# A change to a kernel

A Trainium2 kernel in raw Bass. Each change is traced through the code before it is run; then its result is given, and at the end why.

## The inputs

From the reference program:

~~~python
kernel_name = 'mk_seq_preln_d1_jaxref_r8_f2b9a6'
_drawn_inputs = setup_inputs
def setup_inputs(seed: int=0):
    np.random.seed(seed)
    _w = jnp.asarray
    def _L0_attn_setup():
        import jax, jax.numpy as jnp
        import numpy as np
        D_MODEL = 256
        N_HEADS = 16
        N_KV = 4
        GROUP = N_HEADS // N_KV
        D_K = D_MODEL // N_HEADS
        D_V = D_MODEL // N_KV
        THETA = 10000.0
        Q_DIM = N_HEADS * D_K
        K_DIM = N_KV * D_K
        V_DIM = N_KV * D_V
        def _apply_rope(t, sin, cos):
            half = t.shape[-1] // 2
            x1, x2 = (t[..., :half], t[..., half:])
            rot = jnp.concatenate([-x2, x1], axis=-1)
            return t * cos + rot * sin
        key = jax.random.key(seed)
        k1, k2, k3 = jax.random.split(key, 3)
        x = jax.random.normal(k1, (2, 256, D_MODEL), dtype=jnp.float32)
        W_attn = jax.random.normal(k2, (D_MODEL, Q_DIM + K_DIM + V_DIM), dtype=jnp.float32) * 0.02
        W_out = jax.random.normal(k3, (N_HEADS * D_V, D_MODEL), dtype=jnp.float32) * 0.02
        b_out = jnp.zeros((D_MODEL,), dtype=jnp.float32)
        return {'x': x, 'W_attn': W_attn, 'W_out': W_out, 'b_out': b_out}
    _L0_attn_in = _L0_attn_setup()
    def _L0_ffn_setup():
        import jax, jax.numpy as jnp
        import numpy as np
        EPS = 1e-08
        def _quantize(w):
            gamma = jnp.mean(jnp.abs(w))
            return jnp.clip(jnp.round(w / (gamma + EPS)), -1.0, 1.0)
        def _bitlinear(x, w):
            return jnp.matmul(x, _quantize(w).T)
        key = jax.random.key(seed)
        k1, k2, k3, k4 = jax.random.split(key, 4)
        d, h = (256, 704)
        x = jax.random.normal(k1, (4, 256, d), dtype=jnp.float32)
        w1 = jax.random.normal(k2, (h, d), dtype=jnp.float32)
        w2 = jax.random.normal(k3, (h, d), dtype=jnp.float32)
        w3 = jax.random.normal(k4, (d, h), dtype=jnp.float32)
        return {'x': x, 'w1': w1, 'w2': w2, 'w3': w3}
    _L0_ffn_in = _L0_ffn_setup()
    _d = {'L0_attn_x': _L0_attn_in['x'], 'L0_attn_W_attn': _L0_attn_in['W_attn'], 'L0_attn_W_out': _L0_attn_in['W_out'], 'L0_attn_b_out': _L0_attn_in['b_out'], 'L0_ffn_w1': _L0_ffn_in['w1'], 'L0_ffn_w2': _L0_ffn_in['w2'], 'L0_ffn_w3': _L0_ffn_in['w3']}
    _x0 = _d['L0_attn_x']
    _d['L0_attn_x'] = jax.random.normal(jax.random.fold_in(jax.random.key(seed), 1), (1, 2048, 256), dtype=_x0.dtype)
    del _x0
    return _d
def setup_inputs(seed=0):
    import zlib
    import numpy as np
    out = dict(_drawn_inputs(seed))
    spreads = {'L0_attn_b_out': (0.0, 0.304)}
    factors = {'L0_attn_W_attn': 6.77, 'L0_attn_W_out': 7.555}
    for name, (base, spread) in spreads.items():
        noise = np.random.default_rng([zlib.crc32(name.encode()), seed]).standard_normal(out[name].shape)
        drawn = base * np.exp(spread * noise) if base else spread * noise
        out[name] = jnp.asarray(drawn.astype(out[name].dtype))
    for name, factor in factors.items():
        out[name] = (out[name] * factor).astype(out[name].dtype)
    return out
~~~

## The kernel

This version passes the check below. Parts that the changes do not touch are left out, as marked.

~~~python
import concourse.bass as bass
from concourse import mybir
from contextlib import ExitStack
import numpy as np
fp32 = mybir.dt.float32
bf16 = mybir.dt.bfloat16
fp16 = mybir.dt.float16
u32 = mybir.dt.uint32
ALU = mybir.AluOpType
ACT = mybir.ActivationFunctionType
AX = mybir.AxisListType
L, D = 2048, 256
NH, NKV, DK, DV = 16, 4, 16, 64
HF = DK // 2
FF = 704
P = 128
NT = L // P
NC = L // 512
DC = D // P
NB = NH * NC
STEPS = NT // 2
KROWS = 6 * DK
MROW = KROWS
QROWS = KROWS + 4
SHIFT = 8.3125
VW = 130
POOLW = 736
FCH = [(i * P, min(P, FF - i * P)) for i in range((FF + P - 1) // P)]
OC = NH * DV // P
AHEAD = 14
LASTW = 512
ROUNDED = (3, 5)
NR = NC * 3
PSLOTS = 6
TERMS = [(0, 0), (0, 1), (1, 0), (1, 1), (0, 2), (2, 0)]
def layer(nc, x, w_qkv, w_out, b_out, w1t, w2t, w3t, cos_t, sin_t, ksin_t, ident, out):
    q_parts = nc.dram_tensor("q_parts", (3, NH, 2, HF, L), bf16, kind="Internal").ap()
    k_parts = nc.dram_tensor("k_parts", (3, NKV * DK, L), bf16, kind="Internal").ap()
    ctx = ExitStack()
    with ctx:
        def sb(name, shape, dt):
            return ctx.enter_context(nc.sbuf_tensor(name, shape, dt))
        def sem(name):
            return ctx.enter_context(nc.semaphore(name))
        QC = sb("QC", [P, NB, 512], bf16)
        KA = sb("KA", [P, NKV * L], bf16)
        VP = sb("VP", [P, NT, NKV, VW], fp16)
        PF = sb("PF", [P, 4, 1024], fp32)
        PR = sb("PR", [P, 4, 1024], fp16)
        PH = sb("PH", [P, 2, 1024], fp16)
        MX = sb("MX", [P, 4, 4], fp32)
        NM = sb("NM", [P, 4], fp32)
        R1 = sb("R1", [P, 4], fp32)
        MP = sb("MP", [P, 4, 4], bf16)
        EV = sb("EV", [P, 4, 129], fp32)
        CS = sb("CS", [P, 4, DV], fp32)
        RR = sb("RR", [P, 4], fp32)
        XS = sb("XS", [P, NT, D], fp32)
        WO = sb("WO", [P, 2, OC, D], fp16)
        WT = sb("WT", [P, 2 * DC * FF + len(FCH) * D], fp16)
        W1Q = WT[:, 0:DC * FF].rearrange("p (c n) -> p c n", c=DC)
        W2Q = WT[:, DC * FF:2 * DC * FF].rearrange("p (c n) -> p c n", c=DC)
        W3Q = WT[:, 2 * DC * FF:].rearrange("p (c n) -> p c n", c=len(FCH))
        PT = sb("PT", [P, PSLOTS, 3, 512], bf16)
        XNT = sb("XNT", [P, DC, L], fp32)
        ID = sb("ID", [P, P], fp32)
        IDB = sb("IDB", [P, P], bf16)
        IDH = sb("IDH", [P, P], fp16)
        ONES = sb("ONES", [P, P], fp32)
        BO = sb("BO", [P, D], fp32)
        ST = sb("ST", [P, NT, 6], fp32)
        MV = sb("MV", [P, NT, 2], fp32)
        RS = sb("RS", [P, 6, NT], fp32)
        WS = sb("WS", [P, 16], fp32)
        AM = sb("AM", [P, 2], fp32)
        YS = sb("YS", [P, 1], fp32)
        WC = sb("WC", [P, 8], fp32)
        SC = sb("SC", [P, 8], fp32)
        QCF = QC[:, :, :].rearrange("p b n -> p (b n)").bitcast(fp32)
        XN = PF[:, :, :].rearrange("p a b -> p (a b)").rearrange("p (t n) -> p t n", t=NT)
        VF = PF[:, :, :].rearrange("p a b -> p (a b)")
        COS = WO[:, :, :, :].rearrange("p w c n -> p (w c n)").bitcast(fp32)
        SIN = WT[:, 0:2 * L].bitcast(fp32)
        KSIN = QCF[:, 8192:10240]
        RT = QCF[:, 10240:15360].rearrange("p (s n) -> p s n", n=512)
        WQ = PR[:, :, :].rearrange("p a b -> p (a b)").bitcast(fp32)[:, 0:1280].rearrange("p (c n) -> p c n", c=DC)
        QF = QC[:, :, :].rearrange("p b n -> p (b n)").bitcast(fp16)\
            .rearrange("p (b w i e) -> p b w i e", b=NB, w=2, i=4)
        CT = KA[:, :].bitcast(fp16).rearrange("p (r i w c t) -> p r i w c t", r=2, i=2, w=2, c=OC)
        CTW = KA[:, :].bitcast(u32).rearrange("p (r i n) -> p r i n", r=2, i=2)
        WR = XNT[:, 1, :]
        X2 = PF[:, :, :].rearrange("p a b -> p (a b)").rearrange("p (t n) -> p t n", t=NT)
        T2H = PR[:, :, :].rearrange("p a b -> p (a b)").rearrange("p (c t) -> p c t", c=DC)
        T2L = XNT[:, 0, :].bitcast(fp16).rearrange("p (c t) -> p c t", c=DC)
        HP = QCF[:, 0:6144].bitcast(fp16).rearrange("p (r q f t) -> p r q f t", r=2, q=2, f=len(FCH))
        SG = QCF[:, 8192:9216].rearrange("p (r t) -> p r t", r=2)
        HD = QCF[:, 9216:11264].rearrange("p (r t) -> p r t", r=4)
        PHI = PF[:, :, :].rearrange("p a b -> p (a b)").bitcast(bf16)\
            .rearrange("p (a b two) -> p a b two", a=4, two=2)[:, :, :, 1]
        PTF = PT[:, :, :, :].rearrange("p a b c -> p (a b c)").bitcast(fp32)
        RW1, RW2, RW3 = PTF[:, 0:DC * FF], PTF[:, DC * FF:2 * DC * FF], \
            PTF[:, 2 * DC * FF:2 * DC * FF + len(FCH) * D]
        PS = ctx.enter_context(nc.psum_tensor("PS", [P, 8, 512], fp32))
        SCO = PS[:, 0:4, :]
        ACC = PS[:, 6:8, :].rearrange("p b (i n) -> p (b i) n", i=2)
        MT = PS[:, 4, :].bitcast(bf16)
        xin = [sem(f"xin{j}") for j in range(NC)]
        (wq_in, k_tab_in, q_tab_in, id_in, bo_in, wo_in) = map(sem, (
            "wq_in", "k_tab_in", "q_tab_in", "id_in", "bo_in", "wo_in"))
        rw_in = [sem(f"rw_in{i}") for i in range(3)]
        (ones_set, idb_set, cst_set) = map(sem, ("ones_set", "idb_set", "cst_set"))
        dch = sem("dch")
        (std_a, xn_ready, tr_ready, xnt_a, rw_zero) = map(sem, ("std_a", "xn_ready", "tr_ready", "xnt_a", "rw_zero"))
        (k_ready, q_ready, v_ready, v_sb, roped, hi_a, rem_p, mid_a, low_p) = map(sem, (
            "k_ready", "q_ready", "v_ready", "v_sb", "roped", "hi_a", "rem_p", "mid_a", "low_p"))
        parts_out = [sem(f"parts_out{i}") for i in range(PSLOTS)]
        q_in = [sem(f"q_in{j}") for j in range(NC + 1)]
        (k_in, k_ones, amax_d, aall_p, vscale, v_hi, vp_ready) = map(sem, (
            "k_in", "k_ones", "amax_d", "aall_p", "vscale", "v_hi", "vp_ready"))
        (wabs, wsum, wgam, w_tern) = map(sem, ("wabs", "wsum", "wgam", "w_tern"))
        s_ready = sem("s_ready")
        e_done = sem("e_done")
        x_ready = sem("x_ready")
        x_read = sem("x_read")
        nm_d = sem("nm_d")
        mt_ready = sem("mt_ready")
        m_rows = sem("m_rows")
        r_pool = sem("r_pool")
        r_dve = sem("r_dve")
        p_round = sem("p_round")
        pv_done = sem("pv_done")
        evac = sem("evac")
        rr_d = sem("rr_d")
        cs_p = sem("cs_p")
# ... lines 135 to 137 left out
        ctx_lo = sem("ctx_lo")
# ... lines 139 to 144 left out
        def kv_of(b):
            return b // (NB // NKV)
        def max_tiles(s):
            return [(1 if s < 1 else 2, (2 * s + AHEAD) % 16 + n) for n in range(2)]
        def high_part(s):
            return PH[:, ROUNDED.index(s) % 2, :] if s in ROUNDED else PHI[:, s % 4, :]
        def exponentials(eng, b, s):
            if s in ROUNDED:
                eng.wait_ge(p_round, len(ROUNDED) * b + ROUNDED.index(s) + 1)
            else:
                eng.wait_ge(e_done, 8 * b + s + 1)
        def rotated(i):
            return (None, i, 64) if i < NC else ((i - NC) % 2, (i - NC) // 2, P)
        def q_bank(j, half):
            return (6, 0, 2, 0)[j] + half
        def sent(i):
            before = [16 * (1 if n < NC else 3) for n in range(i % PSLOTS, i + 1, PSLOTS)]
            return parts_out[i % PSLOTS], sum(before)
        def v_part(h, at):
            return VP[:, h * NT // 2:(h + 1) * NT // 2, :, at:at + DV].rearrange("p t k e -> p (t k) e")
        def v_float(h):
            return VF[:, h * 2048:(h + 1) * 2048].rearrange("p (a e) -> p a e", e=DV)
        def context_half(eng, copy, done, words, m, i, hp):
            eng.wait_ge(ct_ready, m + 1)
            if m >= 2 and hp == 0:
                eng.wait_ge(y_ready, 2 * (m - 1))
            rows, banks = slice(64 * hp, 64 * hp + 64), PS[64 * i:64 * i + 64, 2 * hp:2 * hp + 2, :]
            if words:
                copy(CTW[rows, m % 2, i, :], banks.rearrange("p b n -> p (b n)").bitcast(u32)).then_inc(done, 1)
            else:
                copy(CT[rows, m % 2, i, :, :, :].rearrange("p w c t -> p (w c t)"),
                     banks.rearrange("p b n -> p (b n)").bitcast(fp16)).then_inc(done, 1)
        @block.sync
        def _(sp):
# ... lines 179 to 190 left out
            def send(i):
                half, j, _ = rotated(i)
                tok = slice(j * 512, (j + 1) * 512)
                sp.wait_ge(low_p, i + 1)
                if half is None:
                    sp.dma_start(k_parts[:, :, tok].rearrange("q r n -> r q n"), PT[0:64, i % PSLOTS, :, :]
                                 ).then_inc(parts_out[i % PSLOTS], 16)
                else:
                    for q in range(3):
                        sp.dma_start(q_parts[q, :, half, :, tok], PT[:, i % PSLOTS, q, :]
                                     ).then_inc(parts_out[i % PSLOTS], 16)
            def rows_of(g):
                return slice(DK * g, DK * (g + 1))
# ... lines 204 to 211 left out
            for j in range(NC):
                for i in range(NC + (2 * j + 1 if j else 0), min(NC + 2 * j + 3, NR)):
                    send(i)
                for i in (NC + 2 * j, NC + 2 * j + 1):
# ... lines 216 to 239 left out
        def _(pool):
# ... lines 241 to 246 left out
            def remainder(i):
                _, _, rows = rotated(i)
                pool.wait_ge(hi_a, i + 1)
                if i >= 3:
                    pool.wait_ge(low_p, i - 2)
                nc.gpsimd.tensor_tensor(RT[0:rows, 7 + i % 3, :], RT[0:rows, 4 + i % 3, :],
                                        PT[0:rows, i % PSLOTS, 0, :], ALU.subtract).then_inc(rem_p, 1)
            def low(i):
                _, _, rows = rotated(i)
                pool.wait_ge(mid_a, i + 1)
                nc.gpsimd.tensor_tensor(PT[0:rows, i % PSLOTS, 2, :], RT[0:rows, 7 + i % 3, :],
                                        PT[0:rows, i % PSLOTS, 1, :], ALU.subtract).then_inc(low_p, 1)
# ... lines 259 to 269 left out
            pool.wait_ge(rw_zero, 1)
            def pool_block(b, first=False, width=POOLW):
                for s in range(STEPS):
                    t = 8 * b + s
                    exponentials(pool, b, s)
                    if not (first and s < 4):
                        pool.wait_ge(pv_done, t - 3)
                    nc.gpsimd.tensor_tensor(PR[:, s % 4, 0:width], PF[:, s % 4, 0:width], high_part(s)[:, 0:width],
                                            ALU.subtract).then_inc(r_pool, 1)
                    if s == 3 and not first:
                        add_parts(b - 1)
            def add_parts(b):
                pool.wait_ge(evac, b + 1)
                nc.gpsimd.tensor_tensor(CS[:, :, :], EV[:, :, 0:DV], EV[:, :, DV + 1:129], ALU.add).then_inc(cs_p, 1)
            pool_block(0, first=True)
            with pool.Fori(1, NB - 2) as b:
                pool_block(b)
# ... lines 287 to 296 left out
        def _(act):
            def hi(i):
                _, _, rows = rotated(i)
                act.wait_ge(roped, i + 1)
                if i >= PSLOTS:
                    act.wait_ge(*sent(i - PSLOTS))
                nc.scalar.copy(PT[0:rows, i % PSLOTS, 0, :], RT[0:rows, 4 + i % 3, :]).then_inc(hi_a, 1)
            def mid(i):
                _, _, rows = rotated(i)
                act.wait_ge(rem_p, i + 1)
                nc.scalar.copy(PT[0:rows, i % PSLOTS, 1, :], RT[0:rows, 7 + i % 3, :]).then_inc(mid_a, 1)
            def v_out(n):
                act.wait_ge(v_ready, n + 1)
                nc.scalar.copy(VF[:, n * 512:(n + 1) * 512], PS[:, 6 + n % 2, :]).then_inc(v_sb, 1)
            def v_high(h):
                act.wait_ge(vscale, 1)
                nc.scalar.activation(v_part(h, 0), v_float(h), ACT.Copy, scale=SC[:, 5:6]).then_inc(v_hi, 1)
            def square_root(j, done):
                act.wait_ge(var_d, len(sqrts) + 1)
                nc.scalar.activation(RS[:, 1, 4 * j:4 * j + 4], RS[:, 0, 4 * j:4 * j + 4], ACT.Sqrt).then_inc(done, 1)
                sqrts.append(j)
# ... lines 318 to 334 left out
            def take_out(b):
                act.wait_ge(pv_done, 8 * b + 8)
                nc.scalar.copy(EV[:, :, :], ACC[:, :, 0:129]).then_inc(evac, 1)
            def max_rows(b):
                act.wait_ge(mt_ready, b + 1)
                nc.scalar.copy(QC[MROW:MROW + 4, bass.ds(b, 1), :].rearrange("p o n -> p (o n)"),
                               MT[MROW:MROW + 4, 0:512]).then_inc(m_rows, 1)
            def context_high(b):
                act.wait_ge(norm_d, b + 1)
                nc.scalar.copy(QF[:, bass.ds(b, 1), 0, :, :].rearrange("p o i e -> p (o i) e"),
                               CS[:, :, :]).then_inc(ctx_hi, 1)
            w_abs = (W1Q, W2Q, W3Q)
            def sum_abs(m):
                act.wait_ge(rw_in[m], 16 if m < 2 else 32)
                if m == 2:
                    act.wait_ge(rw_zero, 1)
                nc.scalar.activation(w_abs[m].rearrange("p c n -> p (c n)").bitcast(bf16), (RW1, RW2, RW3)[m],
                                     ACT.Abs, accum_out=WS[:, m:m + 1]).then_inc(wabs, 1)
            def act_block(b, first=False, ahead=2):
                for s in range(STEPS):
                    t = 8 * b + s
                    act.wait_ge(s_ready, t + 1)
                    if first and s in (0, 2):
                        act.wait_ge(vp_ready, 1 + s // 2)
                    if not (first and s < 4):
                        act.wait_ge(pv_done, t - 3)
                    nc.scalar.activation(PF[:, s % 4, :].rearrange("p (k n) -> p k n", k=2),
                                         SCO[:, 2 * (s % 2):2 * (s % 2) + 2, :], ACT.Exp).then_inc(e_done, 1)
                    if s in ROUNDED:
                        act.wait_ge(e_done, t + 1)
                        nc.scalar.copy(PH[:, ROUNDED.index(s) % 2, :], PF[:, s % 4, :]).then_inc(p_round, 1)
                    if s == 1 and not first:
                        take_out(b - 1)
                    if s == 6 and ahead >= 1:
                        max_rows(b + 1)
                    if s == 7 and not first:
                        context_high(b - 1)
                    if first and s in (3, 5, 7):
                        sum_abs((s - 3) // 2)
                    if s == 4 and ahead == 0:
                        act.wait_ge(wo_scale, 1)
                        nc.scalar.activation(WO[:, 0, :, :].rearrange("p c n -> p (c n)"), WR, ACT.Copy,
# ... lines 377 to 380 left out
            max_rows(0)
            act_block(0, first=True)
            with act.Fori(1, NB - 2) as b:
                act_block(b)
            act_block(NB - 2, ahead=1)
            act_block(NB - 1, ahead=0)
            take_out(NB - 1)
            def norm_high(j):
                for c in range(DC):
                    act.wait_ge(t2_ready, 2 * j + c + 1)
                    nc.scalar.copy(T2H[:, c, j * 512:(j + 1) * 512], PS[:, 6 + c, :]).then_inc(t2_hi, 1)
# ... lines 392 to 401 left out
            def hidden_hi(i):
                j, f = divmod(i, len(FCH))
                act.wait_ge(hid_d, i + 1)
                if j >= 2:
                    act.wait_ge(o_ready, 4 * (j - 1))
                rows = FCH[f][1]
                nc.scalar.copy(HP[0:rows, j % 2, 0, f, :], HD[0:rows, i % 4, :]).then_inc(hh_a, 1)
            NG = NC * len(FCH)
# ... lines 410 to 422 left out
        def _(dve):
            count = [0]
            def step(ins):
                ins.then_inc(dch, 1)
                count[0] += 1
                return count[0]
            def need(n):
                dve.wait_ge(dch, n)
            def rstd(j, std, n):
                r = [RS[:, k, 4 * j:4 * j + 4] for k in range(6)]
                nc.vector.tensor_scalar(r[0], MV[:, 4 * j:4 * j + 4, 1], 1e-5, None, ALU.add).then_inc(var_d, 1)
                dve.wait_ge(var_d, n)
                dve.wait_ge(std, j + 1)
                need(step(nc.vector.reciprocal(r[2], r[1])))
                need(step(nc.vector.tensor_tensor(r[3], r[2], r[2], ALU.mult)))
                need(step(nc.vector.tensor_tensor(r[4], r[3], r[0], ALU.mult)))
                need(step(nc.vector.tensor_scalar(r[3], r[4], -0.5, 1.5, ALU.mult, ALU.add)))
                need(step(nc.vector.tensor_tensor(r[5], r[2], r[3], ALU.mult)))
            def normalised(j, to, done):
                for n in range(4 * j, 4 * j + 4):
                    nc.vector.tensor_scalar(to[:, n, :], XS[:, n, :], MV[:, n, 0:1], RS[:, 5, n:n + 1],
                                            ALU.subtract, ALU.mult).then_inc(done, 1)
            def layer_norm(j):
                dve.wait_ge(xin[j], 16)
                for n in range(4 * j, 4 * j + 4):
                    at = step(nc.vector.bn_stats(ST[:, n, :], XS[:, n, :]))
                for n in range(4 * j, 4 * j + 4):
                    need(at - 3 + n - 4 * j)
                    last = step(nc.vector.bn_aggr(MV[:, n, :], ST[:, n, :]))
                need(last)
                rstd(j, std_a, j + 1)
                normalised(j, XN, xn_ready)
            def rope(i):
# ... lines 456 to 463 left out
                if half is None:
# ... lines 465 to 467 left out
                    need(step(nc.vector.tensor_tensor(RT[0:64, p2, :], kp[64:128, :], KSIN[64:128, tok], ALU.mult)))
                else:
                    dve.wait_ge(q_ready, j + 1)
                    qa, qb = PS[:, q_bank(j, half), :], PS[:, q_bank(j, 1 - half), :]
                    step(nc.vector.tensor_tensor(RT[:, p1, :], qa, COS[:, tok], ALU.mult))
                    need(step(nc.vector.tensor_tensor(RT[:, p2, :], qb, SIN[:, tok], ALU.mult)))
                nc.vector.tensor_tensor(RT[0:rows, 4 + i % 3, :], RT[0:rows, p1, :], RT[0:rows, p2, :],
                                        ALU.subtract if half == 0 else ALU.add).then_inc(roped, 1)
            layer_norm(0)
            dve.wait_ge(id_in, 16)
# ... lines 478 to 487 left out
            def largest_v(h):
                dve.wait_ge(v_sb, NC * (h + 1))
                return nc.vector.tensor_reduce(AM[:, h:h + 1], VF[:, h * 2048:(h + 1) * 2048], AX.X, ALU.max,
                                               apply_absolute_value=True)
# ... lines 492 to 494 left out
            def maximum(b, u):
                dve.wait_ge(x_ready, 16 * b + u + 1)
                if u == 0 and not (isinstance(b, int) and b == 0):
                    dve.wait_ge(nm_d, 5 * b - 4)
                nc.vector.tensor_reduce(MX[:, u // 4, u % 4:u % 4 + 1], PS[:, 4 + u % 2, :], AX.X,
                                        ALU.max).then_inc(x_read, 1)
            def split_max(b, k):
                if k == 0:
                    dve.wait_ge(x_read, 16 * b + 16)
                    ins = nc.vector.tensor_reduce(NM[:, :], MX[:, :, :], AX.X, ALU.max, negate=True)
                else:
                    dve.wait_ge(nm_d, 5 * b + k)
                    ins = (None,
                           lambda: nc.vector.tensor_copy(MP[:, :, 0], NM[:, :]),
                           lambda: nc.vector.tensor_tensor(R1[:, :], NM[:, :], MP[:, :, 0], ALU.subtract),
                           lambda: nc.vector.tensor_copy(MP[:, :, 1], R1[:, :]),
                           lambda: nc.vector.tensor_tensor(MP[:, :, 2], R1[:, :], MP[:, :, 1], ALU.subtract))[k]()
                ins.then_inc(nm_d, 1)
            def normalise(b, k):
                if k == 0:
                    dve.wait_ge(evac, b + 1)
                    nc.vector.reciprocal(RR[:, :], EV[:, :, DV]).then_inc(rr_d, 1)
                else:
                    dve.wait_ge(rr_d, b + 1)
                    dve.wait_ge(cs_p, b + 1)
                    rr = RR[:, :].rearrange("p (i o) -> p i o", o=1).to_broadcast([P, 4, DV])
                    nc.vector.tensor_tensor(CS[:, :, :], CS[:, :, :], rr, ALU.mult).then_inc(norm_d, 1)
            def context_low(b):
                dve.wait_ge(ctx_hi, b + 1)
                at = QF[:, bass.ds(b, 1), :, :, :]
                nc.vector.tensor_tensor(at[:, :, 1, :, :].rearrange("p o i e -> p (o i) e"), CS[:, :, :],
                                        at[:, :, 0, :, :].rearrange("p o i e -> p (o i) e"),
                                        ALU.subtract).then_inc(ctx_lo, 1)
            def ternary(i, k):
                raw, q = ((RW1, W1Q), (RW2, W2Q), (RW3, W3Q))[i]
                if k == 0:
                    need(step(nc.vector.tensor_scalar(raw, raw, WS[:, 12 + i:13 + i], -1.0, ALU.mult, ALU.max)))
                elif k == 1:
                    need(step(nc.vector.tensor_scalar(raw, raw, 1.0, 12582912.0, ALU.min, ALU.add)))
                else:
                    nc.vector.tensor_scalar(q.rearrange("p c n -> p (c n)"), raw, -12582912.0, None,
                                            ALU.add).then_inc(w_tern, 1)
            def weights(at):
                if at == 2:
                    dve.wait_ge(wsum, 1)
                    need(step(nc.vector.tensor_scalar(WS[:, 8:11], PS[:, 4, 256:259], 1.0 / (D * FF), 1e-8,
                                                      ALU.mult, ALU.add)))
                    nc.vector.reciprocal(WS[:, 12:15], WS[:, 8:11]).then_inc(wgam, 1)
                    dve.wait_ge(wgam, 1)
                if at in (4, 5):
                    dve.wait_ge(wo_in, 16)
                    need(step(nc.vector.tensor_reduce(AM[:, at - 4:at - 3], WR[:, (at - 4) * 1024:(at - 3) * 1024], AX.X,
                                                      ALU.max, apply_absolute_value=True)))
                if at == 5:
                    nc.vector.tensor_reduce(WC[:, 0:1], AM[:, :], AX.X, ALU.max).then_inc(wo_amax, 1)
                if at in (6, 7, 8):
                    ternary(0, at - 6)
                if at == 9:
                    dve.wait_ge(wo_all, 1)
                    power_of_two(WC, wo_scale)
                    dve.wait_ge(dch, count[0])
                    nc.vector.tensor_tensor(YS[:, :], WC[:, 6:7], SC[:, 6:7], ALU.mult).then_inc(wo_scale, 1)
                if at in (10, 11, 12):
                    ternary(1, at - 10)
                if at in (13, 14):
                    h = slice((at - 13) * OC // 2, (at - 12) * OC // 2)
                    dve.wait_ge(wo_hi, 1)
                    nc.vector.scalar_tensor_tensor(
                        out=WO[:, 1, h, :], in0=WR.rearrange("p (c n) -> p c n", c=OC)[:, h, :], scalar=WC[:, 5:6],
                        in1=WO[:, 0, h, :], op0=ALU.mult, op1=ALU.subtract).then_inc(wo_lo, 1)
            def dve_block(b, first=False, ahead=2):
                width = POOLW if ahead >= 2 else LASTW
                for s in range(STEPS):
                    t = 8 * b + s
                    exponentials(dve, b, s)
                    if not (first and s < 4):
                        dve.wait_ge(pv_done, t - 3)
                    nc.vector.tensor_tensor(PR[:, s % 4, width:], PF[:, s % 4, width:], high_part(s)[:, width:],
                                            ALU.subtract).then_inc(r_dve, 1)
                    if not first and s in (4, 5):
                        normalise(b - 1, s - 4)
                    for n, (d, u) in enumerate(max_tiles(s)):
                        if d <= ahead:
                            maximum(b + d, u)
                        if ahead >= 1 and 1 <= 2 * s + n <= 5:
                            split_max(b + 1, 2 * s + n - 1)
                    if s == STEPS - 1 and not first:
                        context_low(b - 1)
                    if ahead < 2:
                        weights(8 * (1 - ahead) + s)
            def power_of_two(c, done):
                need(step(nc.vector.tensor_scalar(c[:, 2:3].bitcast(u32), c[:, 1:2].bitcast(u32), 0x7f800000, None,
                                                  ALU.bitwise_and)))
                need(step(nc.vector.tensor_scalar(c[:, 3:4], c[:, 2:3], 2.0 ** -100, 2.0 ** 126, ALU.max, ALU.min)))
                need(step(nc.vector.reciprocal(c[:, 4:5], c[:, 3:4])))
                step(nc.vector.tensor_scalar(c[:, 6:7], c[:, 3:4], 2.0 ** -13, None, ALU.mult))
                nc.vector.tensor_scalar(c[:, 5:6], c[:, 4:5], 2.0 ** 13, None, ALU.mult).then_inc(done, 1)
            def v_low(h):
                dve.wait_ge(vscale, 1)
                dve.wait_ge(v_hi, h + 1)
                nc.vector.scalar_tensor_tensor(
                    out=v_part(h, DV + 1), in0=v_float(h), scalar=SC[:, 5:6], in1=v_part(h, 0),
                    op0=ALU.mult, op1=ALU.subtract).then_inc(vp_ready, 1)
            for u in range(16):
                maximum(0, u)
                if u == 0:
                    need(step(largest_v(1)))
                    nc.vector.tensor_reduce(SC[:, 0:1], AM[:, :], AX.X, ALU.max).then_inc(amax_d, 1)
                if u == 3:
                    dve.wait_ge(aall_p, 1)
                    power_of_two(SC, vscale)
            for k in range(5):
                split_max(0, k)
            for h in range(2):
                v_low(h)
            for u in range(AHEAD):
                maximum(1, u)
            dve_block(0, first=True)
            with dve.Fori(1, NB - 2) as b:
                dve_block(b)
            dve_block(NB - 2, ahead=1)
            dve_block(NB - 1, ahead=0)
            dve.wait_ge(wo_scale, 2)
            def norm_low(j):
                for c in range(DC):
                    dve.wait_ge(t2_hi, 2 * j + c + 1)
                    tok = slice(j * 512, (j + 1) * 512)
                    nc.vector.tensor_tensor(T2L[:, c, tok], PS[:, 6 + c, :], T2H[:, c, tok],
                                            ALU.subtract).then_inc(t2_lo, 1)
            for hp in range(2):
                context_half(dve, nc.vector.tensor_copy, ct_d, True, 0, 0, hp)
            for k in range(2):
                normalise(NB - 1, k)
            context_low(NB - 1)
            for n in range(NT):
                if n % 2 == 0 and n < NT - 2:
                    for hp in range(2):
                        context_half(dve, nc.vector.tensor_copy, ct_d, True, n // 2 + 1, 0, hp)
                dve.wait_ge(y_ready, n + 1)
                dve.wait_ge(bo_p, n + 1)
                need(step(nc.vector.scalar_tensor_tensor(
                    out=XS[:, n, :], in0=PS[:, 4 + n % 2, 0:D], scalar=YS[:, 0:1], in1=XS[:, n, :],
                    op0=ALU.mult, op1=ALU.add)))
                need(step(nc.vector.bn_stats(ST[:, n, :], XS[:, n, :])))
                nc.vector.bn_aggr(MV[:, n, :], ST[:, n, :]).then_inc(y_read, 1)
                if n % 4 == 3:
                    dve.wait_ge(y_read, n + 1)
                    rstd(n // 4, std2_a, NC + n // 4 + 1)
                    normalised(n // 4, X2, x2_ready)
                if n % 4 == 1 and n >= 5:
                    norm_low(n // 4 - 1)
                if n == 10:
                    for k in range(3):
                        ternary(2, k)
            NG = NC * len(FCH)
            def hidden_lo(i):
                j, f = divmod(i, len(FCH))
                rows = FCH[f][1]
                dve.wait_ge(hh_a, i + 1)
                nc.vector.tensor_tensor(HP[0:rows, j % 2, 1, f, :], HD[0:rows, i % 4, :], HP[0:rows, j % 2, 0, f, :],
                                        ALU.subtract).then_inc(hl_d, 1)
            def results(j):
                for i in range(4):
                    n = 4 * j + i
                    dve.wait_ge(o_ready, n + 1)
                    nc.vector.tensor_tensor(XS[:, n, :], XS[:, n, :], PS[:, 6 + n % 2, 0:D], ALU.add).then_inc(o_sb, 1)
            for i in range(NG):
                if i == 2:
                    norm_low(NC - 1)
                rows = FCH[i % len(FCH)][1]
                dve.wait_ge(sig_a, i + 1)
                if i >= 4:
# ... lines 667 to 674 left out
            results(NC - 1)
        @block.tensor
        def _(pe):
            def q_tile(j):
                if j == 3:
                    pe.wait_ge(roped, NC + 4)
                for half in range(2):
                    for c in range(DC):
                        last = nc.tensor.matmul(PS[:, q_bank(j, half), :], WQ[:, c, P * (1 + half):P * (2 + half)],
                                                XNT[:, c, j * 512:(j + 1) * 512], start=c == 0, stop=c == DC - 1)
                last.then_inc(q_ready, 1)
            def v_tile(n):
                if n == 0:
                    pe.wait_ge(roped, NC + 2)
                if n >= 2:
                    pe.wait_ge(v_sb, n - 1)
                for i in range(2):
                    tt = 2 * n + i
                    for c in range(DC):
                        last = nc.tensor.matmul(PS[:, 6 + n % 2, i * D:(i + 1) * D], XNT[:, c, tt * P:(tt + 1) * P],
                                                WQ[:, c, 3 * P:3 * P + NKV * DV], start=c == 0, stop=c == DC - 1)
                last.then_inc(v_ready, 1)
            pe.wait_ge(id_in, 16)
            for j in range(NC):
                tok = slice(j * 512, (j + 1) * 512)
                if j >= 2:
                    pe.wait_ge(xnt_a, 2 * (j - 1))
                for i in range(4):
                    n = 4 * j + i
                    pe.wait_ge(xn_ready, n + 1)
                    for c in range(DC):
                        last = nc.tensor.transpose(PS[:, 2 * (j % 2) + c, i * P:(i + 1) * P],
                                                   XN[:, n, c * P:(c + 1) * P], ID[:])
                last.then_inc(tr_ready, 1)
                if j == 0:
                    pe.wait_ge(wq_in, 16)
                pe.wait_ge(xnt_a, 2 * (j + 1))
                if j >= 2:
                    pe.wait_ge(roped, j - 1)
                for c in range(DC):
                    last = nc.tensor.matmul(PS[:, 4 + j % 2, :], WQ[:, c, 0:P], XNT[:, c, tok],
                                            start=c == 0, stop=c == DC - 1)
                last.then_inc(k_ready, 1)
                if j == 1:
                    q_tile(0)
            for j in (1, 2):
                q_tile(j)
            for n in range(2 * NC):
                v_tile(n)
                if n == 4:
                    q_tile(3)
            def max_tile(b, u):
                i, c = divmod(u, 4)
                if not (isinstance(b, int) and b == 0 and u < 2):
                    pe.wait_ge(x_read, 16 * b + u - 1)
                nc.tensor.matmul(PS[:, 4 + u % 2, :],
                                 QC[0:KROWS, bass.ds(b, 1), i * P:(i + 1) * P].rearrange("p o n -> p (o n)"),
                                 KA[0:KROWS, bass.ds(kv_of(b) * L + c * 512, 512)],
                                 start=True, stop=True).then_inc(x_ready, 1)
            def max_transposes(b):
                pe.wait_ge(nm_d, 5 * b + 5)
                for i in range(4):
                    last = nc.tensor.transpose(MT[MROW:MROW + 4, i * P:(i + 1) * P], MP[:, i, :], IDB[:])
                last.then_inc(mt_ready, 1)
            def scores(b, s):
                for k in range(2):
                    last = nc.tensor.matmul(SCO[:, 2 * (s % 2) + k, :],
                                            KA[0:QROWS, bass.ds(kv_of(b) * L + (2 * s + k) * P, P)],
                                            QC[0:QROWS, bass.ds(b, 1), :].rearrange("p o n -> p (o n)"),
                                            start=True, stop=True)
                last.then_inc(s_ready, 1)
            def product(b, s, k):
                for i in range(4):
                    col = k * 512 + i * P
                    for w, (p, cols) in enumerate(((high_part(s), 129), (PR[:, s % 4, :], 65 if s in ROUNDED else 129))):
                        last = nc.tensor.matmul(
                            ACC[:, i, 0:cols], p[:, col:col + P],
                            VP[:, 2 * s + k, bass.ds(kv_of(b), 1), 0:cols].rearrange("p o e -> p (o e)"),
                            start=(s == 0 and k == 0 and i % 2 == 0 and w == 0),
                            stop=(s == STEPS - 1 and k == 1 and w == 1), skip_group_check=True)
                return last
            def tile(b, s, n, ahead):
                d, u = max_tiles(s)[n]
                if d <= ahead:
                    max_tile(b + d, u)
            def pe_block(b, first=False, ahead=2):
                for s in range(STEPS):
                    t = 8 * b + s
                    if s < STEPS - 2 or ahead >= 1:
                        pe.wait_ge(e_done, t + 1)
                        if s < STEPS - 2:
                            scores(b, s + 2)
                        else:
                            if s == STEPS - 2:
                                pe.wait_ge(m_rows, b + 2)
                            scores(b + 1, s - (STEPS - 2))
                    if s != 5:
                        tile(b, s, 0, ahead)
                    if s == 1 and ahead == 1:
                        pe.wait_ge(ones_set, 1)
                        pe.wait_ge(wabs, 3)
                        pe.wait_ge(x_read, 16 * NB)
                        nc.tensor.matmul(PS[:, 4, 256:259], ONES[:], WS[:, 0:3], start=True, stop=True).then_inc(wsum, 1)
                    if s == 4 and ahead == 1:
                        pe.wait_ge(wgam, 1)
                    if s == 0 and not first:
                        pe.wait_ge(evac, b)
                    pe.wait_ge(r_pool, t + 1)
                    product(b, s, 0)
                    if s == 5:
                        if ahead >= 2:
                            pe.wait_ge(m_rows, b + 2)
                        tile(b, s, 0, ahead)
                    tile(b, s, 1, ahead)
                    pe.wait_ge(r_dve, t + 1)
                    product(b, s, 1).then_inc(pv_done, 1)
                    if s == 4 and ahead >= 1:
                        if ahead >= 2:
                            pe.wait_ge(x_read, 16 * (b + 2) + max_tiles(4)[0][1] + 1)
                        max_transposes(b + 1)
            pe.wait_ge(k_in, 16 * len(TERMS))
            pe.wait_ge(roped, NC)
            pe.wait_ge(q_in[0], 16 * len(TERMS))
            pe.wait_ge(k_ones, 1)
            pe.wait_ge(idb_set, 2)
            pe.wait_ge(cst_set, 2)
            for u in range(16):
                max_tile(0, u)
            pe.wait_ge(x_read, 16)
            max_transposes(0)
            pe.wait_ge(m_rows, 1)
            pe.wait_ge(roped, NR)
            pe.wait_ge(q_in[1], 16 * len(TERMS))
            for u in range(AHEAD):
                max_tile(1, u)
                if u in (0, 6):
                    scores(0, u // 6)
            pe.wait_ge(vp_ready, 2)
            pe.wait_ge(v_sb, 2 * NC)
            pe.wait_ge(q_in[2], 16 * len(TERMS))
            pe_block(0, first=True)
            pe.wait_ge(q_in[3], 16 * len(TERMS))
            pe.wait_ge(q_in[4], 16 * len(TERMS))
            with pe.Fori(1, NB - 3, 2) as b:
                pe_block(b)
                pe_block(b + 1)
            pe_block(NB - 3)
            pe_block(NB - 2, ahead=1)
            pe_block(NB - 1, ahead=0)
            def turn(m):
                if m >= 1:
                    pe.wait_ge(ct_a, 2 * m)
                    pe.wait_ge(ct_d, 2 * m)
                pe.wait_ge(ctx_lo, (NH - 1) * NC + m // 2 + 1)
                for h in range(NH):
                    hp, c = h % 2, h // 2
                    for w in range(2):
                        last = nc.tensor.transpose(
                            PS[:, 2 * hp + w, c * P // 2:(c + 1) * P // 2].bitcast(fp16),
                            QF[:, h * NC + m // 2, w, 2 * (m % 2):2 * (m % 2) + 2, :].rearrange("p i e -> p (i e)"),
                            IDH[:])
                last.then_inc(ct_ready, 1)
            def project(n):
                pe.wait_ge((ct_d, ct_a)[n % 2], 2 * (n // 2 + 1))
                if n >= 2:
                    pe.wait_ge(y_read, n - 1)
                for c in range(OC):
                    for k, (w, v) in enumerate(((0, 0), (0, 1), (1, 0))):
                        last = nc.tensor.matmul(PS[:, 4 + n % 2, 0:D], CT[:, n // 2 % 2, n % 2, w, c, :],
                                                WO[:, v, c, :], start=(c == 0 and k == 0),
                                                stop=(c == OC - 1 and k == 2))
                last.then_inc(y_ready, 1)
            def second_turn(j):
                if j >= 1:
                    pe.wait_ge(t2_lo, 2 * j)
                for c in range(DC):
                    for i in range(4):
                        pe.wait_ge(x2_ready, 4 * j + i + 1)
                        last = nc.tensor.transpose(PS[:, 6 + c, i * P:(i + 1) * P],
                                                   X2[:, 4 * j + i, c * P:(c + 1) * P], ID[:])
                    last.then_inc(t2_ready, 1)
            pe.wait_ge(e_done, 8 * NB)
            turn(0)
            pe.wait_ge(wo_lo, 2)
            for m in range(NT // 2):
                if 0 < m < NT // 2 - 1:
                    turn(m + 1)
                project(2 * m)
                if m == 0:
                    turn(1)
                if m % 2 == 0 and m >= 2:
                    second_turn(m // 2 - 1)
                project(2 * m + 1)
            def up(i):
                j, f = divmod(i, len(FCH))
                h0, rows = FCH[f]
                tok = slice(j * 512, (j + 1) * 512)
                if i >= 3:
                    pe.wait_ge(hid_d, i - 2)
                for w, wq in enumerate((W1Q, W2Q)):
                    for c in range(DC):
                        for k, part in enumerate((T2H, T2L)):
                            last = nc.tensor.matmul(PS[0:rows, 2 * (i % 3) + w, :], wq[:, c, h0:h0 + rows],
                                                    part[:, c, tok], start=(c == 0 and k == 0),
                                                    stop=(c == DC - 1 and k == 1))
                last.then_inc(g_ready, 1)
            def down(j):
                pe.wait_ge(hl_d, (j + 1) * len(FCH))
                for i in range(4):
                    n = 4 * j + i
                    if n >= 2:
                        pe.wait_ge(o_sb, n - 1)
                    for f, (_, rows) in enumerate(FCH):
                        for k in range(2):
                            last = nc.tensor.matmul(PS[:, 6 + n % 2, 0:D], HP[0:rows, j % 2, k, f, i * P:(i + 1) * P],
                                                    W3Q[0:rows, f, :], start=(f == 0 and k == 0),
                                                    stop=(f == len(FCH) - 1 and k == 1))
                    last.then_inc(o_ready, 1)
            pe.wait_ge(w_tern, 3)
            for j in range(NC):
                if j == 0:
                    pe.wait_ge(y_read, NT)
                pe.wait_ge(t2_lo, 2 * (j + 1))
                for f in range(len(FCH)):
                    up(j * len(FCH) + f)
                    if j == 0 and f == 2:
# ... lines 901 to 906 left out
def kernel(**inputs):
    import concourse.bacc as bacc
    from concourse.bass_utils import run_bass_kernel_spmd
    def arr(name):
        return np.ascontiguousarray(inputs["L0_" + name])
# ... lines 912 to 920 left out
    arrays = {
# ... lines 922 to 928 left out
        "cos_t": np.tile(np.cos(ang) * half, (P // HF, 1)),
        "sin_t": np.tile(np.sin(ang) * half, (P // HF, 1)),
        "ksin_t": np.tile(np.concatenate([np.sin(ang) * -half, np.sin(ang) * half]), (NKV, 1)),
# ... lines 932 to 934 left out
    args = [nc.dram_tensor(n + "_dram", a.shape, fp32, kind="ExternalInput").ap() for n, a in arrays.items()]
    out = nc.dram_tensor("out_dram", (L, D), fp32, kind="ExternalOutput").ap()
# ... lines 937 to 940 left out
~~~

## The check

Each version is built for the chip and then run in the instruction-level simulator with its race detector on. The run must end, and the outputs must be finite and agree with the reference within bounds. A version can fail by a data race, a semaphore race, a deadlock, NaN or inf, wrong values, a read of memory that it has not written, or a refusal by the build. The simulator fills memory that was never written with NaN and refuses most reads of bytes that still belong to an earlier tile.

## Change 1, to the kernel above

~~~diff
--- before.py
+++ after.py
@@ -29,7 +29,7 @@
 OC = NH * DV // P
 AHEAD = 14
 LASTW = 512
-ROUNDED = (3, 5)
+ROUNDED = ()
 NR = NC * 3
 PSLOTS = 6
 TERMS = [(0, 0), (0, 1), (1, 0), (1, 1), (0, 2), (2, 0)]
@@ -757,40 +757,47 @@
                 d, u = max_tiles(s)[n]
                 if d <= ahead:
                     max_tile(b + d, u)
+            def later_scores(b, s, ahead):
+                if s < STEPS - 3 or ahead >= 1:
+                    pe.wait_ge(e_done, 8 * b + s + 2)
+                    if s < STEPS - 3:
+                        scores(b, s + 3)
+                    else:
+                        if s == STEPS - 3:
+                            pe.wait_ge(m_rows, b + 2)
+                        scores(b + 1, s - (STEPS - 3))
             def pe_block(b, first=False, ahead=2):
                 for s in range(STEPS):
                     t = 8 * b + s
-                    if s < STEPS - 2 or ahead >= 1:
-                        pe.wait_ge(e_done, t + 1)
-                        if s < STEPS - 2:
-                            scores(b, s + 2)
-                        else:
-                            if s == STEPS - 2:
-                                pe.wait_ge(m_rows, b + 2)
-                            scores(b + 1, s - (STEPS - 2))
-                    if s != 5:
+                    if s != 4:
                         tile(b, s, 0, ahead)
+                    if s == 0:
+                        later_scores(b, s, ahead)
+                        tile(b, s, 1, ahead)
+                        if not first:
+                            pe.wait_ge(evac, b)
                     if s == 1 and ahead == 1:
                         pe.wait_ge(ones_set, 1)
                         pe.wait_ge(wabs, 3)
                         pe.wait_ge(x_read, 16 * NB)
                         nc.tensor.matmul(PS[:, 4, 256:259], ONES[:], WS[:, 0:3], start=True, stop=True).then_inc(wsum, 1)
-                    if s == 4 and ahead == 1:
-                        pe.wait_ge(wgam, 1)
-                    if s == 0 and not first:
-                        pe.wait_ge(evac, b)
                     pe.wait_ge(r_pool, t + 1)
                     product(b, s, 0)
-                    if s == 5:
+                    if s > 0:
+                        later_scores(b, s, ahead)
+                    if s == 4:
                         if ahead >= 2:
                             pe.wait_ge(m_rows, b + 2)
                         tile(b, s, 0, ahead)
-                    tile(b, s, 1, ahead)
+                    if s > 0:
+                        tile(b, s, 1, ahead)
                     pe.wait_ge(r_dve, t + 1)
                     product(b, s, 1).then_inc(pv_done, 1)
-                    if s == 4 and ahead >= 1:
+                    if s == 3 and ahead >= 1:
                         if ahead >= 2:
-                            pe.wait_ge(x_read, 16 * (b + 2) + max_tiles(4)[0][1] + 1)
+                            pe.wait_ge(x_read, 16 * (b + 2) + max_tiles(3)[0][1] + 1)
+                        else:
+                            pe.wait_ge(wgam, 1)
                         max_transposes(b + 1)
             pe.wait_ge(k_in, 16 * len(TERMS))
             pe.wait_ge(roped, NC)
@@ -812,6 +819,8 @@
             pe.wait_ge(vp_ready, 2)
             pe.wait_ge(v_sb, 2 * NC)
             pe.wait_ge(q_in[2], 16 * len(TERMS))
+            pe.wait_ge(e_done, 1)
+            scores(0, 2)
             pe_block(0, first=True)
             pe.wait_ge(q_in[3], 16 * len(TERMS))
             pe.wait_ge(q_in[4], 16 * len(TERMS))
~~~

### Trace

1. The diff, hunk by hunk.
 - `ROUNDED = ()` sends every step through `PHI`. `PH` and `p_round` fall out of use, and the remainder product takes 129 columns at every step.
 - `later_scores(b, s, ahead)` replaces the in-line scores. It is three steps ahead instead of two and touches SCO banks 0-3, `e_done`, `m_rows` and `s_ready`.
 - In `pe_block` at s=0, the order becomes tile 0, later scores, tile 1, `evac` wait, then products. At s>0 the scores move between `product(b, s, 0)` and `product(b, s, 1)`.
 - The late tile and its `m_rows` wait move from s=5 to s=4. `max_transposes` moves from s=4 to s=3 and the `wgam` wait goes with it (bank 4).
 - Before `pe_block(0)`, `wait_ge(e_done, 1)` and `scores(0, 2)` are added.

2. Does `ROUNDED=()` leave a stale reader? `exponentials` takes the `e_done, 8 * b + s + 1` branch. `high_part` returns `PHI[:, s % 4, :]`, the upper half of each fp32 word of PF. The ACT copy to PH is never emitted, so nobody waits on `p_round`. The operand types are those that steps 0 and 1 already used, and the split is high plus remainder in fp16. Accuracy does not suffer.

3. SCO slots. `scores(b, s+3)` writes pair (s+3)%2 = (s+1)%2. The last content of that pair is step s+1, read by Exp s+1, and `e_done >= 8b+s+2` covers it. First trip: `scores(0,2)` goes to banks 0-1 after e_done 1, then `scores(0,3)` goes to banks 2-3 after e_done 2. At s=5 `scores(b+1,0)` goes to banks 0-1 after e_done 8b+7 (Exp 6). At s=7 `scores(b+1,2)` waits for e_done 8b+9, which is Exp (b+1,0). With ahead=0 only s<5 issues scores, so the last is step 7. The slots hold.

4. Can the PE hang? At (b,0), e_done 8b+2 needs `scores(b,1)`, issued at (b-1,6), and pv_done 8b-2, which is past. `evac b` then needs take_out(b-1), which follows that Exp and needs pv_done 8b. At (b,4), m_rows b+2 comes from ACT after Exp (b,6). Its scores were issued at (b,3), its pv_done bound is 8b+3, and `mt_ready` comes at the end of (b,3). In block 0, ACT passes `sum_abs(0)` and `sum_abs(1)` first. These wait on weight loads whose issuing lines are left out, so nothing is concluded from them. No cycle shows in the printed lines.

5. Bank 4 at the moved transposes. `max_tiles(3)` is u=4,5, so the wait is x_read 16(b+2)+5, meaning that tile 4 in bank 4 has been read. nm_d 5(b+1)+5 is reached at DVE s=2. The next bank 4 tile is u=6 at s=4, behind m_rows b+2. DVE is on bank 5 for u=5. In block NB-2, the weight-sum matmul's bank 4 result is read at DVE s=2, and `wgam` is waited for before the transposes. `scores(b+1,0)` at s=5 follows m_rows b+2, so the QC max rows are written. This closes.

6. PF and PR reuse. Exp t waits for pv_done t-3. Product t-4 itself waited for r_pool and r_dve of t-4, so both remainder readers are through. In block 0, Exp 0 has vp_ready 1 and Exp 2 has vp_ready 2, so VF is consumed before PF replaces it. EV: take_out(b) waits for pv_done 8b+8, behind r_dve(b,7), and the reciprocal stands earlier, at DVE s=4.

7. What else did the old score position order? CS has a Pool writer, `add_parts(b)`: `tensor_tensor(CS[:, :, :], EV..., EV...)`, at Pool (b+1, 3). Its last readers for the previous block are ACT `context_high(b-1)` at (b,7) and DVE `context_low(b-1)` at (b,7). `context_low` is traced after `r_dve` of (b,7) and after both `maximum` calls of that step. Is the overwrite still behind it?

8. Waits before the Pool write at (b+1,3): `e_done >= 8(b+1)+4`, `pv_done >= 8(b+1)`, and `evac >= b+1`.
 - pv_done 8(b+1) is product (b,7,1). It needs r_dve 8b+8, which DVE posts before `context_low(b-1)`, so it is no proof.
 - evac b+1 is take_out(b) on ACT, gated by that same pv_done. It covers ACT's own `context_high(b-1)`, earlier in the FIFO, but not the DVE reader.
 - e_done 8(b+1)+4 is Exp (b+1,3), gated by `scores(b+1,3)`.

9. Old path: `scores(b+1,3)` stood at PE (b+1,1). That is after (b+1,0) had executed `wait_ge(r_dve, 8(b+1)+1)`, whose increment follows `context_low(b-1)` on DVE. The chain was context_low, r_dve, scores, Exp 3, Pool. It held.

10. New path: `scores(b+1,3)` is issued in `later_scores(b+1, 0)`, before that r_dve wait. PE has by then passed x_read 16(b+2)+13 from `max_tile(b+2,14)`, the read of tile 12 at DVE (b,7), n=0. This precedes `context_low` too. Tile 15's wait (x_read +14, tile 13) also precedes it and in any case stands after the scores. e_done 8(b+1)+2 brings in Exp (b+1,1), with no later DVE event. ACT's waits up to Exp (b+1,3) are s_ready, pv_done and norm_d b (from DVE (b,5)), plus mt_ready, whose nm_d values come from DVE s<=2. None lies after `context_low(b-1)`.

11. Numbers, b=1: DVE (1,7) reads CS in `context_low(0)`. Pool (2,3) writes CS in `add_parts(1)` after e_done 20, pv_done 16 and evac 2. DVE has guaranteed only r_dve 16 and x_read 61, both before the CS read. Does any semaphore posted by `context_low` reach Pool? It posts `ctx_lo`, and the printed Pool block never waits on it. The Pool block and `add_parts` are printed in full, so no hidden line intervenes. ACT and Pool can reach this point while DVE is still at `context_low`, so the write-after-read is unordered. It recurs in later blocks.

12. Is the DVE write of CS similarly exposed? `normalise(b,1)` waits for cs_p b+1, and DVE's wait for pv_done 8(b+1)+2 before it, behind r_dve 8(b+1)+2, covers `context_low(b-1)`. Its order after Pool's write comes from cs_p, and Pool's next write of CS waits for pv_done 8(b+2), behind r_dve 8(b+1)+8, which DVE posts after it; that leaves only the pair in step 11.

13. Weighing: slots, bank 4, values and progress all close on what is printed. The CS write by Pool against the CS read by DVE lost its only chain when `scores(·,3)` moved ahead of the first r_dve wait of the block. The schedule may often leave time between the two, so numbers could come out right, but a race detector working on semaphore order should report it. The forecast is a data race on CS, met first at Pool block 2, step 3.

Verdict before the run: it fails with a data race (chance of passing: 13 in 100).

### Result

The version failed with a data race.

~~~text
RaceCondition: Single-core race (core 0)
WRITE(CS) without proper synchronization with prior op READ(CS) which is DVE instruction #216, but this WRITE is only synchronized with DVE instructions through #214.
Prior Instruction I-1419 : DVE TensorTensor out=[dt.float16@QC_set:R[DVE_tmp_1432][[32768, 128], [1, 256]]] in=[dt.float32@CS_set:[[256, 128], [1, 256]], dt.float16@QC_set:R[DVE_tmp_1426][[32768, 128], [1, 256]]] op=AluOpType.subtract  update:S[ctx_lo]++1
Current Instruction I-321 :  PL TensorTensor wait:S[evac]>=R[Pool_Pool___fori_287_i_snap_290] out=[dt.float32@CS_set:[[256, 128], [1, 256]]] in=[dt.float32@EV_set:[[516, 128], [129, 4], [1, 64]], dt.float32@EV_set+65:[[516, 128], [129, 4], [1, 64]]] op=AluOpType.add  update:S[cs_p]++1
~~~

## Trying a fix

Steps 7 to 11 found it. The WRITE(CS), Pool I-321 waiting on `evac`, is `add_parts(b)`. The READ(CS), DVE I-1419 updating `ctx_lo`, is `context_low(b-1)`, DVE #216; the write is ordered only through #214. Pool must wait for `ctx_lo` to reach b.

~~~diff
--- before.py
+++ after.py
@@ -280,4 +280,5 @@
                         add_parts(b - 1)
             def add_parts(b):
+                pool.wait_ge(ctx_lo, b)
                 pool.wait_ge(evac, b + 1)
                 nc.gpsimd.tensor_tensor(CS[:, :, :], EV[:, :, 0:DV], EV[:, :, DV + 1:129], ALU.add).then_inc(cs_p, 1)
~~~

`context_low(0)` to `context_low(b-1)` post b increments, so the wait covers the last DVE read of CS. The next increment needs `normalise(b, 1)`, hence `cs_p` from the guarded write, so no uncounted increment races. Pool waits for events of block b, which need nothing from Pool (b+1,3): no cycle. At b=0 the count is zero and passes. The remaining risk is another ordering lost in the late blocks or the left-out Pool tail; the printed chains there appear sound. Chance of passing: 87 in 100.

The patched version passed the check.

The pass confirms that the added `ctx_lo` wait closes the reported pair and leaves no deadlock in the simulator; the patched version was not run on a chip. It is a cure and keeps all of change 1. It gives up only the overlap of Pool's CS write with `context_low(b-1)`. "Pool must wait for `ctx_lo` to reach b" is too strong: any order that puts that read before the write would do. The Pool tail is left out, so for those lines the pass is the evidence and not a printed chain.

## Why change 1 failed

The rule comes from the message and from the Trainium skill's overview ("Trainium Architecture — The Big Picture"): engines are ordered only by semaphores. Before the change, the `r_dve` wait ahead of `scores(b+1,3)` protected CS, though nothing in that line names the buffer. A chip has no such order either. A late DVE would read the new block's CS and store a wrong low part; how often is not run.

The trace in hindsight. The forecast of a data race on CS was right. Steps 9 and 10 decided it, with the lost `r_dve` wait and tile 12 as the last DVE event covered; the counts in step 11 hold when recounted. Step 4 declined to conclude on the weight loads because their issuing lines are left out; the patched version, with the same PE order, shows in the simulator that they cause no hang. Its pass also supports there the readings of SCO slots, bank 4 and PF reuse in steps 3, 5 and 6, and shows that the outputs stay within the bounds. It does not show step 2's "Accuracy does not suffer", which goes too far: steps 3 and 5 exchanged an fp16 high part for the upper half word in bf16, which can leave a larger remainder to be rounded to fp16. A chip run of either version is not run.

To carry over. When an instruction is issued earlier, list every wait it used to stand behind and check which unrelated buffers, here CS between Pool and DVE, relied on that wait through the chain of semaphores. An increment does not order what its engine does after it, so a read placed after the step's `r_dve` is not covered by it.
